# A change to a kernel

A Trainium2 kernel in raw Bass for eight cores. Each change is traced through the code before it is run; then its result is given, and at the end why.

## The inputs

The reference program's inputs, by name, type and shape, before any split over the cores:

~~~text
L0_attn_hidden_states: float32 [8, 2048, 1024]
L0_attn_ln1_g: float32 [1024]
L0_attn_ln1_b: float32 [1024]
L0_attn_ln2_g: float32 [1024]
L0_attn_ln2_b: float32 [1024]
L0_attn_q_U: float32 [1024, 16, 48]
L0_attn_q_V: float32 [16, 48, 64]
L0_attn_q_b: float32 [16, 64]
L0_attn_k_U: float32 [1024, 16, 48]
L0_attn_k_V: float32 [16, 48, 64]
L0_attn_k_b: float32 [16, 64]
L0_attn_v_U: float32 [1024, 16, 48]
L0_attn_v_V: float32 [16, 48, 64]
L0_attn_v_b: float32 [16, 64]
L0_attn_out_U: float32 [1024, 768]
L0_attn_out_V: float32 [768, 1024]
L0_attn_out_b: float32 [1024]
L0_attn_fc1_U: float32 [1024, 512]
L0_attn_fc1_V: float32 [512, 4096]
L0_attn_fc1_b: float32 [4096]
L0_attn_fc2_U: float32 [4096, 512]
L0_attn_fc2_V: float32 [512, 1024]
L0_attn_fc2_b: float32 [1024]
L0_ffn_W_r: float32 [1024, 1024]
L0_ffn_W_k: float32 [1024, 1024]
L0_ffn_W_v: float32 [1024, 1024]
L0_ffn_mu_r: float32 [1024]
L0_ffn_mu_k: float32 [1024]
~~~

## The kernel

This version passes the check below. Parts that the changes do not touch are left out, as marked.

~~~python
import numpy as np
from contextlib import ExitStack
import concourse.bass as bass
import concourse.mybir as mybir
from concourse.bass_utils import run_bass_kernel_spmd
F32 = mybir.dt.float32
BF16 = mybir.dt.bfloat16
AF = mybir.ActivationFunctionType
ALU = mybir.AluOpType
D = 1024
T = 2048
CH = 8
# ... lines 13 to 16 left out
NM = 6
# ... lines 18 to 20 left out
TB = 512
NT = 16
# ... lines 23 to 30 left out
def feat_chunks(A):
    A = np.ascontiguousarray(_f32(A))
    C, X = A.shape
    return np.ascontiguousarray(A.reshape(C // 128, 128, X).transpose(1, 0, 2).reshape(128, -1))
# ... lines 35 to 45 left out
def prep_host(inputs):
# ... lines 47 to 84 left out
    f1V = _f32(inputs["L0_attn_fc1_V"])
    g["fc1V"] = np.ascontiguousarray(
        f1V.reshape(4, 128, 4, 1024).transpose(1, 2, 0, 3).reshape(128, -1))
# ... lines 88 to 90 left out
    def add(name, arr):
        arr = _f32(arr)
        reg[name] = sum(c.shape[1] for c in cols)
        cols.append(arr)
# ... lines 95 to 108 left out
    def addb(name, arr):
        breg[name] = sum(c.shape[1] for c in bcols)
        bcols.append(_f32(arr))
# ... lines 112 to 146 left out
def build_program(host):
    nc = bass.Bass("TRN2", target_bir_lowering=False)
    es = ExitStack()
    def sem(name):
        return es.enter_context(nc.semaphore(name))
# ... lines 152 to 190 left out
    def at(name, cols, dtype, kb):
        return place(name, cols, dtype, R + int(kb * K))
    X = at("X", NT * D, F32, 0)
    f0, f3 = Ffn(), Ffn()
    wk0, wr0, wv0 = at("wk0", CH * D, BF16, 72), at("wr0", CH * D, BF16, 88), at("wv0", CH * D, BF16, 104)
    f0.zT = [at("zTa%d" % i, CH * TB, BF16, 120 + 8 * i) for i in range(2)]
    f0.XR = [at("XRa%d" % i, CH * TB, BF16, 136 + 8 * i) for i in range(2)]
    f0.XK = at("XKa", CH * TB, BF16, 152)
    f0.KA = at("KAa", CH * TB, BF16, 160)
    f0.krl = [at("krla%d" % i, 1024, BF16, 168 + 2 * i) for i in range(2)]
    f0.rt = [at("rta%d" % i, 1024, BF16, 172 + 2 * i) for i in range(2)]
    f0.tt = [at("tta%d" % i, 1024, F32, (176, 180, 192)[i]) for i in range(3)]
    zt = [at("zt%d" % i, D, BF16, 184 + 2 * i) for i in range(4)]
    x1T = [at("x1T%d" % b, CH * TB, BF16, (64, 0, 8, 16)[b]) for b in range(NB)]
    QK = [at("QK%d" % i, 2 * T, BF16, (24, 32, 128, 176)[i]) for i in range(4)]
    QS = [at("QS%d" % j, 2 * TB, BF16, 144 + 2 * j) for j in range(NB)]
    CN = [at("CN%d" % b, 6 * TB, BF16, (40, 48, 56, 160)[b]) for b in range(NB)]
    cs = [at("cs%d" % b, TB, BF16, (46, 54, 62, 166)[b]) for b in range(NB)]
    vU = at("vU", 2 * CH * VC, BF16, 72)
    qU = [at("qU%d" % i, 1024, BF16, (84.5, 184, 186)[i]) for i in range(3)]
    Wk = [at("Wk%d" % i, CH * 384, BF16, (120, 188)[i]) for i in range(2)]
    VA = [at("VA%d" % i, NT * 512, BF16, 88 + 16 * i) for i in range(2)]
    kUT = [at("kUT%d" % p, D, BF16, (126, 142, 128, 130, 126, 142, 194, 174)[p]) for p in range(NP)]
    kbB, qVP = at("kbB", NP * 128, BF16, 132), at("qVP", 2 * NM * 128, BF16, 120)
    kVT, qVTb = at("kVT", 1024, BF16, 136), at("qVTb", 1024, BF16, 138)
    Gs, vVT = at("Gs", 1024, BF16, 140), at("vVT", 1024, BF16, 194)
    AT = [at("AT%d" % i, 1024, BF16, 152 + 2 * i) for i in range(4)]
    ctt = [at("ctt%d" % i, TB, F32, 168 + 2 * i) for i in range(2)]
    cb = [at("cb%d" % i, TB, BF16, 172 + i) for i in range(2)]
    Wo = at("Wo", 6 * D, BF16, 0)
    oU = at("oU", CH * 768, BF16, 88)
    AoT = at("AoT", 6 * 768, BF16, 72)
    oB = at("oB", 6 * 128, BF16, 174)
# ... lines 224 to 243 stand in the diff
    f3.rt = [at("rtb%d" % i, 1024, BF16, 116 + 2 * i) for i in range(2)]
    f3.tt = [at("ttb%d" % i, 1024, F32, (8, 80)[i]) for i in range(2)]
    f0.x = lambda t: X[:, D * t:D * (t + 1)]
    f3.x = lambda t: S[t][:, :]
    f0.wk = lambda c, dk: wk0[:, 2048 * (dk // 2) + 256 * c + 128 * (dk % 2):][:, 0:128]
    f0.wr = lambda c: wr0[:, D * c:D * (c + 1)]
    f0.wv = lambda c: wv0[:, D * c:D * (c + 1)]
    f3.wk = lambda c, dk: wk3[dk // 4][:, 2048 * (dk // 2 % 2) + 256 * c + 128 * (dk % 2):][:, 0:128]
    f3.wr = lambda c: wr3[c // 4][:, D * (c % 4):D * (c % 4 + 1)]
    f3.wv = lambda c: wv3[c // 4][:, D * (c % 4):D * (c % 4 + 1)]
    with ExitStack() as ps:
        DB = [ps.enter_context(nc.psum_tensor("db%d" % i, [128, 2 * TB], F32)) for i in range(4)]
    with ExitStack() as ps:
        PT = [ps.enter_context(nc.psum_tensor("pt%d" % i, [128, 4 * TB], BF16)) for i in range(4)]
    with ExitStack() as ps:
        SD = ps.enter_context(nc.psum_tensor("sd", [128, 5 * TB], F32))
        CT = ps.enter_context(nc.psum_tensor("ct", [128, TB], F32))
        UB = [ps.enter_context(nc.psum_tensor("ub%d" % i, [128, TB], F32)) for i in range(2)]
    def scol(name, j=0):
        off = sreg[name] + j
        return csts[:, off:off + 1]
    nc.const_aps.register(F32, 0.0, scol("zero"))
    nc.const_aps.register(F32, 1.0, scol("one"))
    def bsl(name, j0, n):
        off = breg[name] + j0
        return bcst[:, off:off + n]
    def c3(t, n=TB):
        return t[:, :].rearrange("p (c t) -> p c t", t=n)
    def rows4(ap, b):
        return ap[TB * b:TB * (b + 1), :].rearrange("(k p) d -> p k d", p=128)
    d_const, d_bconst = sem("d_const"), sem("d_bconst")
    d_x = [sem("d_x%d" % t) for t in range(7)]
    d_wk = [sem("d_wkp%d" % p) for p in range(4)]
    d_wr, d_wv = sem("d_wr"), sem("d_wv")
    d_sp = [sem("d_sp%d" % b) for b in range(NB)]
    d_tr = [sem("d_tr%d" % i) for i in range(4)]
    d_hV = sem("d_hV")
    d_vU = [sem("d_vU%d" % i) for i in range(2)]
    d_qU = [sem("d_qU%d" % i) for i in range(3)]
    d_ku = [sem("d_ku%d" % p) for p in range(4)]
    d_sh = [sem("d_sh%d" % j) for j in range(NB)]
    d_oU, d_oV = sem("d_oU"), sem("d_oV")
    d_pk = [sem("d_pk%d" % b) for b in range(NB)]
    d_s = d_ku + d_qU + [sem("d_s%d" % t) for t in range(7, NT)]
    reloaded = [48 if t < 7 else 16 for t in range(NT)]
    d_acc = [sem("d_acc%d" % b) for b in range(NB)]
    d_f1U, d_f2V = sem("d_f1U"), sem("d_f2V")
    d_f1V = [sem("d_f1V%d" % q) for q in range(4)]
    d_f2U = [sem("d_f2U%d" % q) for q in range(4)]
    d_tu = [sem("d_tu%d" % i) for i in range(4)]
    d_out = sem("d_out")
    F0, F3 = FfnSems(sem, "f0"), FfnSems(sem, "f3")
    F0.z = sem("f0_z")
    def pe_k(pe, F, f, b, p):
        if p == 0:
            pe.wait_ge(F.xk, b + 1)
        if b:
            pe.wait_ge(F.sig if p % 2 == 0 else F.kv, 4 * (b - 1) + 3 + p // 2)
        for h in range(2):
            dk = 2 * p + h
            for c in range(CH):
                m = pe.matmul(DB[p][:, TB * h:TB * (h + 1)], f.wk(c, dk),
                              f.XK[:, TB * c:TB * (c + 1)], start=c == 0, stop=c == CH - 1)
        m.then_inc(F.k, 1)
    def pe_r(pe, F, f, b, t):
        if t == 0:
            pe.wait_ge(F.xr, b + 1)
        if t < 2:
            pe.wait_ge(F.relu, 4 * b + 1 + 2 * t)
        else:
            pe.wait_ge(F.sig, 4 * b + t - 1)
        XR = f.XR[b % 2]
        for c in range(CH):
            for h in range(2):
                m = pe.matmul(DB[2 * t % 4][:, TB * h:TB * (h + 1)],
                              XR[:, TB * c + 128 * t:TB * c + 128 * (t + 1)],
                              f.wr(c)[:, TB * h:TB * (h + 1)], start=c == 0, stop=c == CH - 1)
        m.then_inc(F.r, 1)
    def pe_v(pe, F, f, b, t):
        if t == 0:
# ... lines 324 to 378 left out
    def dve_mix_k(dve, F, f, b, kv=None):
        m0 = MIX * b
        Z, XK, XR = c3(f.zT[b % 2]), c3(f.XK), c3(f.XR[b % 2])
# ... lines 382 to 385 left out
        dve.tensor_tensor(XR[:, :, 1:TB], Z[:, :, 1:TB], Z[:, :, 0:TB - 1],
                          ALU.subtract).then_inc(F.mx, 1)
        m = dve.tensor_tensor(XR[:, :, 0:1], Z[:, :, 0:1], h0, ALU.subtract).then_inc(F.mx, 1)
# ... lines 389 to 395 left out
        for c in range(CH):
            m = dve.tensor_scalar(XK[:, c, :], XR[:, c, :], scol("muk", c), None, ALU.mult)
# ... lines 398 to 404 left out
    def dve_mix_r(dve, F, f, b, kv=None):
        m0 = MIX * b + 12
        Z, XR = c3(f.zT[b % 2]), c3(f.XR[b % 2])
        h0 = halo[b % 2][:, :].rearrange("p (c o) -> p c o", o=1)
        for c in range(CH):
            dve.tensor_scalar(XR[:, c, :], XR[:, c, :], scol("mur", c), None,
# ... lines 411 to 413 left out
        dve.tensor_tensor(XR[:, :, 1:TB], XR[:, :, 1:TB], Z[:, :, 0:TB - 1],
                          ALU.add)._wait_ge(F.mx, m0 + 8).then_inc(F.mx, 1)
        dve.tensor_tensor(XR[:, :, 0:1], XR[:, :, 0:1], h0,
                          ALU.add)._wait_ge(F.mx, m0 + 9).then_inc(F.xr, 1)
    groups = [("A", 1), ("A", 2), ("B", 0), ("A", 3), ("B", 1), ("B", 2), ("B", 3)]
# ... lines 419 to 429 left out
    def act_sd_a(act, b, k=None):
        if b == 0:
            act_sd(act, F0, mvA, sdA, k, k + 1, k + 1)
        else:
            act_sd(act, F0, mvA, sdA, 4 * b, 4 * b + 4, 4 * (group("A", b) + 2))
# ... lines 435 to 479 left out
    def act_z(act, kind, b, ks):
        g = group(kind, b)
        rs, nm, t0 = (rsA, nmA, 0) if kind == "A" else (rzB, nnB, 16)
        for k in ks:
# ... lines 484 to 488 left out
            if kind == "A":
# ... lines 490 to 494 left out
    def sp_tr(sp, kind, b):
        g = group(kind, b)
        dst = c3(f0.zT[b % 2] if kind == "A" else x1T[b])
        if kind == "A" and b >= 2:
# ... lines 499 to 512 left out
    def sp_phase0(sp):
# ... lines 514 to 516 left out
        sp_tr(sp, "A", 1)
        sp_x(sp, 2)
        sp_x(sp, 3)
        for b in range(NB - 1):
            if b + 2 < NB:
                sp_tr(sp, "A", b + 2)
# ... lines 523 to 526 left out
    def pe_phase0(pe):
# ... lines 528 to 534 left out
        for b in range(NB):
# ... lines 536 to 548 left out
            for t in range(4):
                if b == NB - 1 and t == 1:
                    pe.wait_ge(u_ev, len(early))
                pe_v(pe, F0, f0, b, t)
    def act_phase0(act):
# ... lines 554 to 558 left out
        for b in range(NB):
            for p in range(4):
                act_relu(act, F0, f0, b, p)
            if b < NB - 1:
# ... lines 563 to 565 left out
                act_z(act, "A", b + 1, range(4))
# ... lines 567 to 584 left out
    def dve_phase0(dve):
# ... lines 586 to 608 left out
        for k in range(4):
            dve.wait_ge(d_tr[k], 16 * (group("A", 1) + 1))
# ... lines 611 to 613 left out
        for b in range(1, NB - 1):
# ... lines 615 to 623 left out
            for k in range(4):
                dve.wait_ge(d_tr[k], 16 * (group("A", b + 1) + 1))
# ... lines 626 to 633 left out
            if p == 2:
                dve_stats_b(dve, b - 1, 3)
        dve_rs_b(dve, b - 1)
        for i, u in enumerate(early):
            dve_unit(dve, u)
            if i in (3, 8):
                dve_aff1(dve, i // 8)
        dve_aff1(dve, b - 1)
        for t in range(4):
            dve_kv(dve, F0, f0, b, t)
            if t == 3:
                dve_beta(dve, 0)
            if t:
                dve_stats_b(dve, b, t - 1)
        for u in prelude[:2]:
            dve_unit(dve, u)
        dve_stats_b(dve, NB - 1, 3)
        for u in prelude[2:4]:
            dve_unit(dve, u)
        dve_rs_b(dve, NB - 1)
        for u in prelude[4:]:
            dve_unit(dve, u)
    F0.hz = sem("f0_hz")
    STEPS = 20
    def step_of(p, j, n):
        return STEPS * p + j * (j + 1) + n
    early = [("G", 0), ("G", 1), ("kb",), ("Wk", 0, 0), ("Wk", 0, 1), ("cc",)] + [
# ... lines 661 to 667 stand in the diff
        return {"Q": CH, "K": CH, "V": CH, "W": 6, "ob": 6, "bo": 6, "fb": 4}.get(u[0], 1)
    def cost(u):
        return {"V": 392, "Wk": 512, "A": 512, "ob": 400, "bo": 512, "fb": 800}.get(u[0], 512) + 6.0
    def room(g, ratio):
        j = [j for j in range(NB) if g % STEPS >= j * (j + 1)][-1]
        n = g % STEPS - j * (j + 1)
        cols = 1024 if n < 2 * j else 896 if n == 2 * j else 384
        return ratio * (4 * cols + 210.0) - (2 * cols + 500.0)
    def fill(jobs, first, last, ratio):
        long, short = ([x for x in jobs if (matmuls(x[2]) == 1) == k] for k in (False, True))
        left, cur, i = 0.0, None, 0
        for g in range(first, last + 1):
            left += room(g, ratio(g))
            tail = min([x for x in short if x[0] <= g], key=lambda x: x[1], default=None)
            if tail and left < cost(tail[2]) and g < tail[1]:
                tail = None
            if tail:
                left -= cost(tail[2])
            while left > 0 or (cur and due <= g) or any(x[1] <= g for x in long):
                if cur is None:
                    ready = [x for x in long if x[0] <= g]
                    if not ready:
                        left = 0.0
                        break
                    x = min(ready, key=lambda x: x[1])
                    long.remove(x)
                    cur, due, i = x[2], x[1], 0
                n = matmuls(cur) - i
                if due > g:
                    n = min(n, max(1, round(left / cost(cur))))
                slots[g].append((cur, i, i + n))
                i += n
                left -= n * cost(cur)
                if i == matmuls(cur):
                    assert g <= due, (cur, g, due)
                    cur = None
            if tail:
                assert g <= tail[1], (tail, g)
                short.remove(tail)
                slots[g].append((tail[2], 0, 1))
        assert not long and not short and cur is None, (long, short, cur)
    def chunk_jobs(m):
        since = (0, 11, STEPS, 2 * STEPS, 3 * STEPS, 4 * STEPS)[m]
        first = (0, 1, 2, 4, 5, 6)[m]
        return [(since, step_of(first, j, 0) - 3, (kind, m, j)) for j in range(NB) for kind in "KQ"]
    fill([(0, 1, u) for u in block_units(1)], 0, 1, lambda g: 5.0)
    fill([(2, 5, u) for u in block_units(2)], 2, 5, lambda g: 2.6)
    fill([(6, 11, u) for u in block_units(3)], 6, 11, lambda g: 1.75)
    jobs = [j for m in range(1, NM) for j in chunk_jobs(m)]
    jobs += [(STEPS + 2 * (2 * p + h - 8), STEPS + 2 * (2 * p + h - 8) + 3, ("Wk", p, h))
# ... lines 718 to 727 stand in the diff
    starts = [(u, True, True) for u in early + prelude] + [
        (u, i == 0, n == matmuls(u)) for s in slots for u, i, n in s]
    on_bank, opened = [None, None], None
    for u, first, last in starts:
        if first:
            if opened is not None:
                k = 1 - unit_bank[opened]
            else:
                k = min(range(2), key=lambda k: unit_no.get(on_bank[k], -1))
            unit_bank[u], unit_prev[u] = k, on_bank[k]
            on_bank[k] = u
            if not last:
                opened = u
        if last:
            unit_no[u] = len(unit_no)
            if opened == u:
                opened = None
    NU = len(unit_no)
    u_pe, u_ev = sem("u_pe"), sem("u_ev")
    a_qk, a_exp, a_msk, a_av = sem("a_qk"), sem("a_exp"), sem("a_msk"), sem("a_av")
    c_tr, c_rc, c_mu, c_n = sem("c_tr"), sem("c_rc"), sem("c_mu"), sem("c_n")
    v_one, v_kb, v_b, v_w, v_sc = sem("v_one"), sem("v_kb"), sem("v_b"), sem("v_w"), sem("v_sc")
    f_b2, f_g2 = sem("f_b2"), sem("f_g2")
    def done(*u):
        return unit_no[u] + 1
    def merged_for(n):
        return (1, 2, 3, 5, 6, 7)[n]
    def pe_unit(pe, u, i0=0, i1=None):
# ... lines 756 to 759 left out
        if i0 == 0:
            if unit_prev[u]:
                pe.wait_ge(u_ev, done(*unit_prev[u]))
# ... lines 763 to 785 left out
        elif kind == "Wk":
            p = u[1]
            if u[2] == 0:
                pe.wait_ge(d_ku[p % 4], 16 * (p // 4 + 1))
                if p == 0:
                    pe.wait_ge(u_ev, done("G", 1))
# ... lines 792 to 795 left out
        elif kind in ("Q", "K"):
# ... lines 797 to 799 left out
            if kind == "K":
                if j == 0 and i0 == 0:
                    pe.wait_ge(u_ev, done("Wk", merged_for(n_), 1))
# ... lines 803 to 821 left out
        elif kind == "A":
            jc = u[1]
            if jc == 0 and u[2] == 0:
                pe.wait_ge(d_oU, 96)
# ... lines 826 to 831 left out
        elif kind == "ob":
# ... lines 833 to 837 left out
        elif kind == "fb":
            if i0 == 0:
                pe.wait_ge(d_f1U, 64)
# ... lines 841 to 848 left out
        elif kind == "bo":
            if u[1] == 0 and i0 == 0:
                pe.wait_ge(d_oV, 96)
                pe.wait_ge(u_ev, done("ob"))
# ... lines 853 to 865 left out
    def dve_unit(dve, u):
# ... lines 867 to 887 left out
        elif kind in ("Q", "K"):
# ... lines 889 to 893 left out
            else:
                if n == 0 and j == 0:
                    dve.wait_ge(u_ev, done("kb"))
# ... lines 897 to 907 left out
        elif kind == "A":
# ... lines 909 to 911 left out
        elif kind == "ob":
            m = dve.tensor_copy(oB[:, :].rearrange("p (j e) -> p j e", e=128),
                                bank[:, 0:6].unsqueeze(2).to_broadcast([128, 6, 128]))
        elif kind == "fb":
            m = dve.tensor_copy(pbias[:, :], bank[:, 0:4])
        elif kind == "bo":
# ... lines 918 to 923 left out
        m._wait_ge(u_pe, g + 1).then_inc(u_ev, 1)
        if kind == "fb":
# ... lines 926 to 929 left out
    def dve_beta(dve, g):
        dve.wait_ge(u_ev, done("Wk", 4 * g + 3, 1))
        v4 = vU[:, CH * VC * g:CH * VC * (g + 1)].rearrange("p (c h e) -> p c h e", h=8, e=RQ + 1)
        dve.tensor_copy(v4[:, :, :, RQ], WB[g][:, :].rearrange("p (c h) -> p c h", h=8))._wait_ge(
            d_vU[g], 64 if g else 16).then_inc(v_b, 1)
    def va4(g, j):
        return VA[g][:, 2048 * j:2048 * (j + 1)].rearrange("p (t e) -> p t e", e=32)
    def act_w(act, g, j):
        v4 = va4(g, j)[:, :, HQ]
        act.activation(v4, v4, AF.Exp, scale=0.125)._wait_ge(
            u_ev, done("V", g, 4 * j + 3)).then_inc(v_w, 1)
# ... lines 941 to 964 left out
    def pe_qk(pe, p, j, i):
# ... lines 966 to 982 left out
        m.then_inc(a_qk, 1)
    def act_exp(act, p, j, i):
# ... lines 985 to 987 left out
        if split(q):
            for s in range(2):
# ... lines 990 to 992 left out
                if s == 0:
                    m._wait_ge(a_qk, q + 1)
        else:
            b0 = TB * sd_bank(q, 0)
            act.activation(c3(AT[q % 4])[:, :, off:TB],
                           SD[:, b0:b0 + 2 * TB].rearrange("p (s t) -> p s t", t=TB)[:, :, off:TB],
                           AF.Exp, scale=0.125)._wait_ge(a_qk, q + 1).then_inc(a_exp, 1)
# ... lines 1000 to 1042 left out
    def pieces(p):
        out = []
        for q in range(4):
            r0 = 96 * p + HQ * q
            n = min(HQ, 128 - r0 % 128)
            out.append((q, 0, r0, n))
            if n < HQ:
                out.append((q, n, r0 + n, HQ - n))
# ... lines 1051 to 1059 left out
    def head_rows(n):
        out, r = [], 128 * n
        while r < 128 * (n + 1):
            k = min(RQ - r % RQ, 128 * (n + 1) - r)
            out.append((r // RQ, r % RQ, r % 128, k))
            r += k
        return out
    def moves(n):
        return sum(len(head_rows(i)) for i in range(n))
    def sp_shift(sp, n, j):
        sp.wait_ge(u_ev, max(done("Q", n, j), done("K", n, j)))
        if n == 0 and j == 0:
            for b in (1, 2):
                sp.wait_ge(d_sp[b], 16)
                sp.wait_ge(F0.z, 4 * group("B", b) + 4)
        if n == 2 and j == 0:
            sp.wait_ge(F0.add, 16)
        if n >= 3 and j == 0:
            sp.wait_ge(a_qk, 40 * (head_rows(n)[-1][0] // 2 - 3))
        for h, i, r, k in head_rows(n):
            q0 = 64 * (h % 2) + i
            sp.dma_start(
                QK[h // 2 % 4][q0:q0 + k, :].rearrange("p (a t) -> p a t", a=2)[:, :, TB * j:TB * (j + 1)],
                QS[j][r:r + k, :].rearrange("p (a t) -> p a t", a=2)).then_inc(d_sh[j], 16)
    def sp_phase1(sp):
        for g in range(STEPS * NP + NORM):
            for u, i0, i1 in slots[g] if g < STEPS * NP else []:
                if u[0] == "Q" and i1 == CH:
                    sp_shift(sp, u[1], u[2])
            for k in range(32):
# ... lines 1090 to 1096 stand in the diff
                for n in range(2 * (j + 1)):
                    yield p, j, n
    def pe_phase1(pe):
        for u in prelude:
            pe_unit(pe, u)
        before = None
        for p, j, n in steps():
            pe_qk(pe, p, j, 2 * n)
            pe_qk(pe, p, j, 2 * n + 1)
            for u, i0, i1 in slots[step_of(p, j, n)]:
                pe_unit(pe, u, i0, i1)
            if before:
                pe_av(pe, before[0], before[1], 2 * before[2])
                pe_av(pe, before[0], before[1], 2 * before[2] + 1)
            before = (p, j, n)
        pe_av(pe, before[0], before[1], 2 * before[2])
        pe_av(pe, before[0], before[1], 2 * before[2] + 1)
    v_end = {u[1:]: g for g, s in enumerate(slots) for u, i0, i1 in s if u[0] == "V" and i1 == CH}
    def weighed(g, lag):
        return [(u[0], u[1] // 4) for u, e in v_end.items() if u[1] % 4 == 3 and e + lag[u[0]] == g]
    def act_phase1(act):
        for p, j, n in steps():
            g = step_of(p, j, n)
            for v in weighed(g, (1, 99999)):
                act_w(act, *v)
            act_exp(act, p, j, 2 * n)
            act_exp(act, p, j, 2 * n + 1)
            for v in weighed(g, (99999, 1)):
                act_w(act, *v)
    def dve_ends(dve, g):
        for k in range(32):
            if last_step[k] + INV == g:
                dve_inv(dve, k)
    def dve_norms(dve, g):
        for k in range(32):
            if last_step[k] + NORM == g:
                dve_norm(dve, k)
    v_first = min(g for g, s in enumerate(slots) for u, i0, i1 in s if u[:2] == ("V", 1))
    def dve_phase1(dve):
        for p, j, n in steps():
            g = step_of(p, j, n)
            for u, i0, i1 in slots[g]:
                if i1 == matmuls(u):
                    dve_unit(dve, u)
            dve_ends(dve, g)
            for v in ([(0, 0)] if g == 0 else weighed(g, (1, 99999))):
                dve_w(dve, *v, 0)
                dve_w(dve, *v, 1)
            if g == v_first - 1:
                dve_beta(dve, 1)
            if g == 3:
                dve_aff1(dve, NB - 1)
            dve_mask(dve, p, j, 2 * n)
            dve_mask(dve, p, j, 2 * n + 1)
            for i in range(2):
# ... lines 1152 to 1159 stand in the diff
    def pool_kut(pool, p):
        pool.dma_start(kUT[p][:, :], dram["kUT"][:, D * p:D * (p + 1)]).then_inc(d_ku[p % 4], 16)
    def pool_qu(pool, n):
        if n >= 3:
            pool.wait_ge(u_pe, done("Q", n - 3, NB - 1))
        pool.dma_start(qU[n % 3][:, :], dram["qU"][:, 1024 * n:1024 * (n + 1)]).then_inc(d_qU[n % 3], 16)
    def pool_vu(pool, g, i=None):
        w0, n = CH * VC * g, CH * VC
        sl = slice(w0, w0 + n) if i is None else slice(w0 + n // 4 * i, w0 + n // 4 * (i + 1))
        pool.dma_start(vU[:, sl], dram["vU"][:, sl]).then_inc(d_vU[g], 16)
    def act_va(act, g):
        act.wait_ge(d_bconst, 16)
        v4 = VA[g][:, :].rearrange("p (t e) -> p t e", e=32)
        act.activation(v4[:, :, HQ:32],
                       bsl("vpad", 0, 32 - HQ).unsqueeze(1).to_broadcast([128, 256, 32 - HQ]),
                       AF.Identity)._wait_ge(F0.r if g == 0 else F0.v, 16).then_inc(v_one, 1)
    def pool_phase0(pool):
        pool.wait_ge(d_x[1], 16)
        for p in range(4):
            pool.dma_start(wk0[:, 2048 * p:2048 * (p + 1)],
                           dram["wkT"][:, 2048 * p:2048 * (p + 1)]).then_inc(d_wk[p], 16)
        for i in range(2):
            pool.dma_start(wr0[:, 4096 * i:4096 * (i + 1)],
                           dram["wrT"][:, 4096 * i:4096 * (i + 1)]).then_inc(d_wr, 16)
        pool.dma_start(X[:, 4 * D:8 * D].rearrange("p (k d) -> p k d", d=D),
                       rows4(x_in, 1)).then_inc(d_x[4], 16)
        for i in range(2):
# ... lines 1187 to 1189 left out
        for b in range(NB):
            for t in range(4):
                if b == 2 and t == 0:
                    pool.wait_ge(F0.r, 12)
                    for k in range(4):
                        pool.wait_ge(d_tr[k], 16 * (group("A", 3) + 1))
# ... lines 1196 to 1216 left out
    def pool_at(pool, p, i):
        pool.wait_ge(a_qk, 40 * p + i)
    def pool_f1v(pool, q, i):
        pool.dma_start(f1V[q][:, 1024 * i:1024 * (i + 1)],
                       dram["fc1V"][:, 4096 * q + 1024 * i:4096 * q + 1024 * (i + 1)]).then_inc(d_f1V[q], 16)
    def pool_phase1(pool):
# ... lines 1223 to 1227 left out
        for n in (1, 2):
            pool_at(pool, 0, 4 + 8 * (n - 1))
            pool_qu(pool, n)
        for p in range(4, 8):
            pool_at(pool, 0, 18 + 4 * (p - 4))
            pool_kut(pool, p)
        for i in range(4):
            pool_at(pool, 1, 4 + 6 * i)
            pool_vu(pool, 1, i)
        pool_at(pool, 1, 30)
        pool.dma_start(bo_bc[:, :], dram["outb_row"].partition_broadcast(128)).then_inc(d_bconst, 16)
        pool.dma_start(fb_bc[:, :], dram["fc2b_row"].partition_broadcast(128)).then_inc(d_bconst, 16)
        for n in range(3, NM):
            pool_qu(pool, n)
            if n == 4:
                pool.wait_ge(u_pe, done("Wk", 7, 1))
                pool.dma_start(vVT[:, :], dram["vVT"]).then_inc(d_hV, 16)
        pool.wait_ge(a_av, 160)
        for i in range(6):
            pool_at(pool, 4, 4 + 2 * i)
            pool.dma_start(oU[:, 1024 * i:1024 * (i + 1)],
                           dram["outU"][:, 1024 * i:1024 * (i + 1)]).then_inc(d_oU, 16)
        for jc in range(2):
            pool_at(pool, 4, 16 + 2 * jc)
            pool.dma_start(oVp[jc][:, :], dram["outV"][:, D * jc:D * (jc + 1)]).then_inc(d_oV, 16)
        for i in range(4):
            pool_at(pool, 4, 20 + 2 * i)
            pool.dma_start(f1U[:, 1024 * i:1024 * (i + 1)],
                           dram["fc1U"][:, 1024 * i:1024 * (i + 1)]).then_inc(d_f1U, 16)
        pool.wait_ge(u_pe, done("Q", NM - 1, 0))
        for jc in range(2, 6):
# ... lines 1259 to 1270 stand in the diff
    m_p2a, m_p2d, m_op, m_o, m_fb = sem("m_p2a"), sem("m_p2d"), sem("m_op"), sem("m_o"), sem("m_fb")
    first_jobs = ([("OP", t) for t in range(8)] + [("F", 0, 0), ("F", 0, 1)]
                  + [("OP", t) for t in range(8, 12)] + [("F", 1, 0), ("F", 1, 1)]
                  + [("OP", t) for t in range(12, 16)] + [("F", 2, 0), ("F", 2, 1)])
    def mlp_jobs():
        for b in range(NB):
            yield ("H", b, 0)
            yield ("H", b, 1)
            if b:
                yield ("O", b - 1, 0)
                yield ("O", b - 1, 1)
            for i in range(16):
                yield ("A", b, i)
                if i + 2 < 16:
                    if b and i in (1, 2):
                        yield ("O", b - 1, i + 1)
                    yield ("H", b, i + 2)
            if b == 0:
                yield ("F", 3, 0)
                yield ("F", 3, 1)
    job_db, job_prev, in_db = {}, {}, [None] * 4
    for n, u in enumerate(first_jobs):
        job_db[u], job_prev[u] = n % 4, in_db[n % 4]
        in_db[n % 4] = u
    n = 0
    acc_prev = in_db[2:4]
    for u in mlp_jobs():
        if u[0] != "A":
# ... lines 1299 to 1312 left out
    def pe_job(pe, u):
        if job_prev[u]:
            pe.wait_ge(*job_out(job_prev[u]))
        elif u[0] == "OP":
# ... lines 1317 to 1320 left out
            if u[1] == 3:
                pe.wait_ge(u_ev, NU)
        bank, kind = DB[job_db[u]], u[0]
        if kind == "OP":
# ... lines 1325 to 1328 left out
            if t == 0:
                pe.wait_ge(u_ev, NU)
# ... lines 1331 to 1337 left out
        elif kind == "F":
# ... lines 1339 to 1344 left out
            for h in range(2):
                pc = 2 * u[2] + h
                for c in range(CH):
                    m = pe.matmul(bank[:, TB * h:TB * (h + 1)],
                                  f1U[:, 512 * c + 128 * pc:512 * c + 128 * (pc + 1)],
                                  x2T[b % 2][:, TB * c:TB * (c + 1)], start=c == 0, stop=c == CH - 1)
            m.then_inc(m_f, 1)
        elif kind == "H":
# ... lines 1353 to 1357 left out
            for e in range(2):
                ic = 2 * i + e
                for pc in range(4):
                    m = pe.matmul(bank[:, TB * e:TB * (e + 1)],
                                  f1V[ic // 8][:, 1024 * pc + 128 * (ic % 8):1024 * pc + 128 * (ic % 8 + 1)],
                                  P1[b][:, TB * pc:TB * (pc + 1)], start=pc == 0, stop=pc == 3)
            m.then_inc(m_h, 1)
        else:
            b, t = u[1], u[2]
            if t == 0:
                pe.wait_ge(m_p2a, b + 1)
                pe.wait_ge(m_p2d, b + 1)
                if b == 0:
                    pe.wait_ge(d_f2V, 64)
            for p2 in range(4):
                for h in range(2):
                    m = pe.matmul(bank[:, TB * h:TB * (h + 1)],
                                  P2[:, TB * p2 + 128 * t:TB * p2 + 128 * (t + 1)],
                                  f2V[:, D * p2 + TB * h:D * p2 + TB * (h + 1)],
                                  start=p2 == 0, stop=p2 == 3)
            m.then_inc(m_op, 1)
    def pe_acc(pe, b, i):
        if i == 0:
            if b == 0:
                pe.wait_ge(*job_out(acc_prev[0]))
                pe.wait_ge(*job_out(acc_prev[1]))
            else:
                pe.wait_ge(m_p2a, b)
                pe.wait_ge(m_p2d, b)
        if b == 0 and i % 4 == 0:
            pe.wait_ge(d_f2U[i // 4], 128)
        pe.wait_ge(m_g, 2 * (16 * b + i + 1))
        for e in range(2):
            ic = 2 * i + e
            for p2 in range(4):
                m = pe.matmul(DB[2 + p2 // 2][:, TB * (p2 % 2):TB * (p2 % 2 + 1)],
                              f2U[ic // 8][:, 512 * (ic % 8) + 128 * p2:512 * (ic % 8) + 128 * (p2 + 1)],
                              HM[i % 4][:, TB * e:TB * (e + 1)], start=ic == 0, stop=ic == 31)
        m.then_inc(m_a, 1)
    def pe_phase2(pe):
        for u in first_jobs:
            pe_job(pe, u)
        for u in mlp_jobs():
            if u[0] == "A":
                pe_acc(pe, u[1], u[2])
            else:
                pe_job(pe, u)
        for i in range(2):
            pe.wait_ge(d_wk[i], 32)
        for p in range(2):
            pe.wait_ge(*job_out(in_db[p]))
            pe_k(pe, F3, f3, 0, p)
        for t in range(4):
            pe_job(pe, ("O", NB - 1, t))
        for p in range(2, 4):
            pe.wait_ge(m_o, 13 + p)
            pe_k(pe, F3, f3, 0, p)
    def act_zu(act, n, wait, t, rs, nm):
        if n >= 4:
            act.wait_ge(d_tu[n % 4], 16 * (n // 4))
        elif n >= 2:
# ... lines 1419 to 1444 left out
    def act_phase2(act):
        act_op_sd(act, 0)
        for t in range(NT):
# ... lines 1448 to 1450 left out
            if t == NT - 1:
                act_p1(act, 2, [0])
            act_zu(act, t, (o_nm, t + 1), t, rsC, nmC)
            if border:
                act_p1(act, t // 4 - 1, [1] if t == NT - 1 else [0, 1])
                if t + 1 < NT:
                    act_op_sd(act, t + 1)
        for b in range(NB):
            for i in range(16):
# ... lines 1460 to 1462 left out
                if b == 3 and i in (6, 7, 8, 9):
                    act_zu(act, NT + i - 6, (F3.nm, 1), i - 6, rsD, nmD)
# ... lines 1465 to 1468 left out
    def dve_hs(dve, t):
        if t == 0:
            dve.wait_ge(u_ev, done("bo", 1))
        dve.scalar_tensor_tensor(S[t][:, :], S[t][:, :], rzB[:, t:t + 1], bo_bc[:, :], ALU.mult,
                                 ALU.add)._wait_ge(d_s[t], reloaded[t]).then_inc(o_hs, 1)
    def dve_op(dve, t):
        dve.wait_ge(o_hs, t + 1)
        dve.scalar_tensor_tensor(S[t][:, :], DB[job_db[("OP", t)]][:, :], nnB[:, t:t + 1],
                                 S[t][:, :], ALU.add, ALU.add)._wait_ge(o_pe, t + 1).then_inc(o_h, 1)
        for k in range(2):
            dve.bn_stats(st6[:, 12 * (t % 4) + 6 * k:12 * (t % 4) + 6 * k + 6],
                         S[t][:, TB * k:TB * (k + 1)])._wait_ge(o_h, t + 1).then_inc(o_bn, 1)
        dve.bn_aggr(mvC[:, 2 * t:2 * t + 2], st6[:, 12 * (t % 4):12 * (t % 4) + 12])._wait_ge(
            o_bn, 2 * t + 2).then_inc(o_ag, 1)
    def dve_op_rs(dve, t):
        dve.reciprocal(rsC[:, t:t + 1], sdC[:, t:t + 1])._wait_ge(o_sd, t + 1).then_inc(o_rs, 1)
        dve.scalar_tensor_tensor(nmC[:, t:t + 1], mvC[:, 2 * t:2 * t + 1], -1.0, rsC[:, t:t + 1],
                                 ALU.mult, ALU.mult)._wait_ge(o_rs, t + 1).then_inc(o_nm, 1)
    def dve_out(dve, b, t):
        n = 4 * b + t
        dve.wait_ge(m_fb, n + 1)
        dve.tensor_tensor(S[n][:, :], DB[job_db[("O", b, t)]][:, :], S[n][:, :],
                          ALU.add)._wait_ge(m_op, n + 1).then_inc(m_o, 1)
    def dve_stats_d(dve, b):
        for t in range(4 * b, 4 * b + 4):
            dve.wait_ge(m_o, t + 1)
            dve_bn(dve, F3, S[t][:, :], mvD[:, 2 * t:2 * t + 2], t, t % 4)
    def dve_phase2(dve):
        for t in range(NT):
            dve_op(dve, t)
            if t and t not in (8, 12):
# ... lines 1500 to 1508 stand in the diff
                    dve_out(dve, b - 1, t)
                dve_stats_d(dve, b - 1)
            if b == 3:
                dve_rs(dve, F3, mvD, sdD, rsD, nmD, 0, 12)
                for i in range(4):
                    dve.wait_ge(d_tu[i], 16 * 5)
                dve.wait_ge(m_h, 56)
                dve.memset(halo[0][:, :], 0.0).then_inc(F3.hz, 1)
                dve.wait_ge(F3.hz, 1)
                dve.wait_ge(m_a, 52)
                dve_mix_k(dve, F3, f3, 0)
                dve_mix_r(dve, F3, f3, 0)
            dve.tensor_copy(P2[:, 2 * TB:4 * TB], DB[3][:, :])._wait_ge(
                m_a, 16 * (b + 1)).then_inc(m_p2d, 1)
        for t in range(4):
            dve_out(dve, NB - 1, t)
            if t % 2 == 0:
# ... lines 1526 to 1536 stand in the diff
    def sp_zu(sp, n, dst):
        sp.wait_ge(o_z, n + 1)
        sp.dma_start_transpose(dst, zu[n % 4][:, :]).then_inc(d_tu[n % 4], 16)
    def sp_phase2(sp):
# ... lines 1541 to 1546 stand in the diff
        sp.wait_ge(m_h, 52)
        for k in range(4):
            sp_zu(sp, NT + k, c3(f3.zT[0])[:, :, 128 * k:128 * (k + 1)])
    def pool_acc(pool, b):
        for t in range(4 * b, 4 * b + 4):
            pool.wait_ge(o_z, t + 1)
            pool.dma_start(S[t][:, :], xs[128 * t:128 * (t + 1), :],
                           accum_op=ALU.add).then_inc(d_acc[b], 16)
    def pool_f2u(pool, q):
        pool.wait_ge(o_pe, 4 * q + 4)
# ... lines 1557 to 1575 stand in the diff
        for i in range(4):
            pool.dma_start(f2V[:, D * i:D * (i + 1)], dram["fc2V"][:, D * i:D * (i + 1)]).then_inc(d_f2V, 16)
        for b in range(NB):
            pool_acc(pool, b)
        for t in range(NT):
            pool.wait_ge(d_acc[t // 4], 64)
            pool.tensor_tensor(S[t][:, :], S[t][:, :], fb_bc[:, :], ALU.add).then_inc(m_fb, 1)
        pool.wait_ge(m_f, 8)
        for i in range(2):
            pool.dma_start(wk3[i][:, :], dram["wkT"][:, 4 * D * i:4 * D * (i + 1)]).then_inc(d_wk[i], 16)
        pool.wait_ge(m_h, 32)
        for i in range(2):
            pool.dma_start(wr3[i][:, :], dram["wrT"][:, 4 * D * i:4 * D * (i + 1)]).then_inc(d_wr, 16)
        pool.wait_ge(m_h, 64)
        for i in range(2):
            pool.dma_start(wv3[i][:, :], dram["wvT"][:, 4 * D * i:4 * D * (i + 1)]).then_inc(d_wv, 16)
    e_v, e_kv, e_add = sem("e_v"), sem("e_kv"), sem("e_add")
    def pe_v_last(pe):
        pe.wait_ge(F3.kv, 14)
        for h in range(2):
            for c in range(CH):
                m = pe.matmul(DB[3][:, TB * h:TB * (h + 1)],
                              f3.KA[:, TB * c + 384:TB * c + 512],
                              f3.wv(c)[:, TB * h:TB * (h + 1)], start=c == 0, stop=c == CH - 1)
            m.then_inc(e_v, 1)
    def dve_last(dve):
        for n in range(12, 15):
            tt = f3.tt[n % 2]
# ... lines 1604 to 1608 left out
            dve.scalar_tensor_tensor(tt[:, :], DB[2 * (n % 4) % 4 + 1][:, :], 0.5, f3.rt[n % 2][:, :],
# ... lines 1610 to 1614 left out
        for h in range(2):
            sl = slice(TB * h, TB * (h + 1))
            dve.scalar_tensor_tensor(f3.tt[1][:, sl], DB[3][:, sl], 0.5, f3.rt[1][:, sl], ALU.mult,
                                     ALU.mult)._wait_ge(e_v, h + 1).then_inc(e_kv, 1)
            dve.tensor_tensor(S[15][:, sl], S[15][:, sl], f3.tt[1][:, sl],
                              ALU.add)._wait_ge(e_kv, h + 1).then_inc(e_add, 1)
    def pe_phase3(pe):
        for b in range(NB):
            if b:
                for p in range(4):
                    pe_k(pe, F3, f3, b, p)
            if b == 0:
                pe.wait_ge(d_wr, 64)
            for t in range(4):
                pe_r(pe, F3, f3, b, t)
            if b == 0:
                pe.wait_ge(d_wv, 64)
            for t in range(3 if b == NB - 1 else 4):
                pe_v(pe, F3, f3, b, t)
        pe_v_last(pe)
    def act_phase3(act):
        for b in range(NB):
            act_relu(act, F3, f3, b, 0)
            act_relu(act, F3, f3, b, 1)
            if b < NB - 1:
                for k in range(4):
                    act_zu(act, NT + 4 * (b + 1) + k, (F3.nm, 2 if b == 2 else 1), 4 * (b + 1) + k, rsD, nmD)
            act_relu(act, F3, f3, b, 2)
            act_relu(act, F3, f3, b, 3)
            for t in range(4):
                act_sig(act, F3, f3, b, t)
                if b == 0 and t == 1:
                    act_sd(act, F3, mvD, sdD, 12, 16, 16)
    def dve_phase3(dve):
        for b in range(NB):
            for p in range(2 if b == 0 else 0, 4):
                dve_sq(dve, F3, f3, b, p)
            if b == 0:
                dve_stats_d(dve, NB - 1)
            if b < NB - 1:
                for i in range(4):
                    dve.wait_ge(d_tu[i], 16 * (b + 6))
                dve_mix_k(dve, F3, f3, b + 1)
                dve_mix_r(dve, F3, f3, b + 1)
            if b == 0:
                dve_rs(dve, F3, mvD, sdD, rsD, nmD, 12, 16)
            if b < NB - 1:
                for t in range(4):
                    dve_kv(dve, F3, f3, b, t)
        dve_last(dve)
    def pool_phase3(pool):
        for b in range(NB - 1):
            for t in range(4):
                pool_add(pool, F3, f3, b, t)
    def sp_phase3(sp):
        for b in range(NB):
            if b < NB - 1:
# ... lines 1672 to 1675 left out
                for k in range(4):
                    sp_zu(sp, NT + 4 * (b + 1) + k,
                          c3(f3.zT[(b + 1) % 2])[:, :, 128 * k:128 * (k + 1)])
            for t in range(4 * b, min(4 * b + 4, NT - 1)):
# ... lines 1680 to 1684 left out
        for h in range(2):
            sp.wait_ge(e_add, 4 + h)
            sp.dma_start(x_out[128 * (NT - 1):, TB * h:TB * (h + 1)],
                         S[NT - 1][:, TB * h:TB * (h + 1)]).then_inc(d_out, 16)
# ... lines 1689 to 1723 left out
def kernel(**inputs):
# ... lines 1725 to 1728 left out
    for c in range(8):
        m = {k: host[k] for k in WTENSORS}
        m["x_in"] = np.ascontiguousarray(x[c])
        in_maps.append(m)
    res = run_bass_kernel_spmd(nc, in_maps, core_ids=list(range(8)))
    return np.stack([np.asarray(res.results[c]["x_out"]) for c in range(8)], axis=0)
~~~

## The check

Each version is built for the chip and then run in the instruction-level simulator with its race detector on. The run must end, and the outputs must be finite and agree with the reference within bounds. A version can fail by a data race, a semaphore race, a deadlock, NaN or inf, wrong values, a read of memory that it has not written, or a refusal by the build. The simulator fills memory that was never written with NaN and refuses most reads of bytes that still belong to an earlier tile.

## Change 1, to the kernel above

~~~diff
--- before.py
+++ after.py
@@ -224,20 +224,20 @@
     oVp = [at("oV%d" % i, D, BF16, (100, 102, 64, 66, 68, 70)[i]) for i in range(6)]
     S = [at("S%d" % t, D, F32, kb) for t, kb in enumerate(
         (12, 16, 20, 24, 28, 32, 36, 136, 140, 144, 148, 84, 88, 92, 96, 100))]
-    x2T = [at("x2T%d" % i, CH * TB, BF16, (128, 152)[i]) for i in range(2)]
+    x2T = [at("x2T%d" % i, CH * TB, BF16, (176, 152)[i]) for i in range(2)]
     P1 = [at("P1%d" % b, 4 * TB, BF16, 104 + 4 * b) for b in range(NB)]
     f1U = at("f1U", CH * 512, BF16, 120)
-    f1V = [at("f1V%d" % q, 4 * 1024, BF16, (184, 176, 64, 72)[q]) for q in range(4)]
+    f1V = [at("f1V%d" % q, 4 * 1024, BF16, (184, 128, 64, 72)[q]) for q in range(4)]
     f2U = [at("f2U%d" % q, CH * 512, BF16, (40, 48, 56, 160)[q]) for q in range(4)]
     f2V = at("f2V", 4 * D, BF16, 0)
     HM = [at("HM%d" % i, 1024, BF16, (8, 10, 80, 82)[i]) for i in range(4)]
     P2 = at("P2", 4 * TB, BF16, 168)
     zu = [at("zu%d" % i, D, BF16, (192, 194, 172, 174)[i]) for i in range(4)]
-    wk3 = [at("wk3%d" % i, 4 * D, BF16, (128, 152)[i]) for i in range(2)]
+    wk3 = [at("wk3%d" % i, 4 * D, BF16, (176, 152)[i]) for i in range(2)]
     wr3 = [at("wr3%d" % i, 4 * D, BF16, (120, 104)[i]) for i in range(2)]
     wv3 = [at("wv3%d" % i, 4 * D, BF16, 64 + 8 * i) for i in range(2)]
     f3.zT = [at("zTb%d" % i, CH * TB, BF16, (184, 160)[i]) for i in range(2)]
-    f3.XR = [at("XRb%d" % i, CH * TB, BF16, (176, 56)[i]) for i in range(2)]
+    f3.XR = [at("XRb%d" % i, CH * TB, BF16, (128, 56)[i]) for i in range(2)]
     f3.XK = at("XKb", CH * TB, BF16, 40)
     f3.KA = at("KAb", CH * TB, BF16, 48)
     f3.krl = [at("krlb%d" % i, 1024, BF16, 112 + 2 * i) for i in range(2)]
@@ -661,7 +661,7 @@
         ("Wk", p, h) for p in range(1, 4) for h in range(2)]
     prelude = [("K", 0, 0), ("Q", 0, 0)] + [("V", 0, t) for t in range(4)]
     slots = [[] for _ in range(STEPS * NP)]
-    RATIO = (1.4, 1.18, 1.15, 1.15, 1.1, 1.09, 1.08, 1.05)
+    RATIO = (1.4, 1.18, 1.15, 1.15, 1.1, 1.09, 1.05, 0.97)
     def block_units(j):
         return [("K", 0, j), ("Q", 0, j)] + [("V", 0, t) for t in range(4 * j, 4 * j + 4)]
     def matmuls(u):
@@ -718,10 +718,10 @@
              for p in range(4, 8) for h in range(2)]
     jobs += [(STEPS * 2, step_of(4, t // 4, 0) - 4, ("V", 1, t)) for t in range(NT)]
     merge = [("A", jc, h) for jc in range(6) for h in range(2)] + [("ob",), ("bo", 0), ("bo", 1), ("fb",)]
-    since = {"A": STEPS * 4 + 14, "ob": STEPS * 5 + 18, "bo": STEPS * 6, "fb": STEPS * 6 + 6}
+    since = {"A": STEPS * 4 + 14, "ob": STEPS * 5 + 18, "bo": STEPS * 6 + 5, "fb": STEPS * 6 + 6}
     for i, u in enumerate(merge):
-        g = since[u[0]] + (2 * i if u[0] == "A" else 5 * u[1] if u[0] == "bo" else 0)
-        jobs.append((g, g + (6 if u[0] == "A" else 12), u))
+        g = since[u[0]] + (2 * i if u[0] == "A" else 2 * u[1] if u[0] == "bo" else 0)
+        jobs.append((g, g + {"A": 6, "ob": 5, "bo": 8}.get(u[0], 12), u))
     jobs += [(STEPS * 6 + 10, STEPS * 8 - 2, ("W", hc, h)) for hc in range(6) for h in range(2)]
     fill(jobs, 11, STEPS * 8 - 2, lambda g: RATIO[g // STEPS])
     unit_no, unit_bank, unit_prev = {}, {}, {}
@@ -1090,7 +1090,7 @@
                 if last_step[k] + NORM == g:
                     sp_pack(sp, k)
     INV, NORM = 1, 2
-    HS = STEPS * 7 + 8
+    HS = {STEPS * 6 + 17 + 3 * t // 2: t for t in range(NT - 1)}
     def steps():
         for p in range(NP):
             for j in range(NB):
@@ -1152,8 +1152,8 @@
                 for v in weighed(g, (99999, 2 + i)):
                     dve_w(dve, *v, i)
             dve_norms(dve, g)
-            if HS <= g < HS + 8:
-                dve_hs(dve, g - HS)
+            if g in HS:
+                dve_hs(dve, HS[g])
         for g in range(STEPS * NP, STEPS * NP + NORM):
             dve_ends(dve, g)
             dve_norms(dve, g)
@@ -1259,12 +1259,13 @@
             pool_at(pool, 5, 2 * jc)
             pool.dma_start(oVp[jc][:, :], dram["outV"][:, D * jc:D * (jc + 1)]).then_inc(d_oV, 16)
         pool.wait_ge(u_pe, done("Q", NM - 1, NB - 1))
-        for i in range(4):
-            pool_at(pool, 6, 8 + 3 * i)
-            pool_f1v(pool, 0, i)
         for t in range(NT - 1):
-            pool_at(pool, 7, 2 + 2 * t)
+            pool_at(pool, 6, 16 + 2 * t) if t < 12 else pool_at(pool, 7, 2 * (t - 12))
             pool_reload(pool, t)
+        for q in range(2):
+            for i in range(4):
+                pool_at(pool, 7, 6 + 8 * q + 2 * i)
+                pool_f1v(pool, q, i)
     o_hs, o_pe, o_h, o_z = sem("o_hs"), sem("o_pe"), sem("o_h"), sem("o_z")
     o_bn, o_ag, o_sd, o_rs, o_nm = sem("o_bn"), sem("o_ag"), sem("o_sd"), sem("o_rs"), sem("o_nm")
     m_f, m_p1, m_h, m_g, m_a = sem("m_f"), sem("m_p1"), sem("m_h"), sem("m_g"), sem("m_a")
@@ -1500,9 +1501,8 @@
                 dve_op_rs(dve, t - 1)
             if t in (7, 11, 15):
                 dve_op_rs(dve, t)
-            if t in (7, 11):
-                for i in range(1, 5):
-                    dve_hs(dve, t + i)
+            if t == 7:
+                dve_hs(dve, NT - 1)
         for b in range(NB):
             if b:
                 for t in range(4):
@@ -1526,11 +1526,11 @@
                 dve_sq(dve, F3, f3, 0, t // 2)
     F3.hz = sem("f3_hz")
     def pool_reload(pool, t):
-        if t == 0:
-            pool.wait_ge(u_ev, done("ob"))
-        if t == 9:
+        if t == 7:
             for j in range(NB):
                 pool.wait_ge(d_sh[j], 16 * moves(NM))
+        if t == 12:
+            pool.wait_ge(u_ev, max(done("ob"), done("A", 5, 1)))
         if t == NT - 1:
             pool.wait_ge(u_pe, NU)
         pool.dma_start(S[t][:, :], xs[128 * t:128 * (t + 1), :]).then_inc(d_s[t], 16)
@@ -1541,6 +1541,8 @@
         for t in range(NT):
             if t % 4 == 0 and t >= 8:
                 sp.wait_ge(m_f, 2 * (t // 4 - 2) + 2)
+            if t == 0:
+                sp.wait_ge(a_qk, 320)
             if t == 4:
                 sp.wait_ge(a_av, 320)
             sp_zu(sp, t, c3(x2T[t // 4 % 2])[:, :, 128 * (t % 4):128 * (t % 4 + 1)])
@@ -1557,19 +1559,18 @@
         for i in range(4):
             pool.wait_ge(d_tu[i], 16 * (q + 1))
         for i in range(8):
+            if q < 2 and i >= 2:
+                pool.wait_ge(d_f2U[q], 16 * (i - 1))
             pool.dma_start(f2U[q][:, 512 * i:512 * (i + 1)],
                            dram["fc2U"][:, 4096 * q + 512 * i:4096 * q + 512 * (i + 1)]).then_inc(
                                d_f2U[q], 16)
     def pool_phase2(pool):
         pool_reload(pool, NT - 1)
-        pool.wait_ge(a_qk, 320)
         pool_f2u(pool, 0)
-        for i in range(4):
-            pool_f1v(pool, 1, i)
-        for q in (1, 2):
-            pool_f2u(pool, q)
+        pool_f2u(pool, 1)
         for i in range(4):
             pool_f1v(pool, 2, i)
+        pool_f2u(pool, 2)
         pool_f2u(pool, 3)
         for i in range(4):
             pool_f1v(pool, 3, i)
~~~

### Trace

1. The hunks, in diff order.
 - Placement: `x2T[0]` and `wk3[0]` go from 128 to 176; `f1V[1]` and `XRb[0]` go from 176 to 128.
 - `RATIO`: the last two entries fall to 1.05 and 0.97.
 - `merge` jobs: `bo` starts at 125 and 127; dues become ob +5, bo +8.
 - `HS` becomes a dict of steps, and `dve_phase1` calls `dve_hs(dve, HS[g])` for t = 0..14.
 - `pool_phase1`: reloads move before `f1V`, and `f1V[1]` joins the phase.
 - `dve_phase2`: only `dve_hs(dve, NT - 1)` remains, at t == 7.
 - `pool_reload`: the `d_sh` wait moves to t = 7; the `ob` wait moves to t = 12 with `("A", 5, 1)` added.
 - `sp_phase2`: a wait `a_qk` 320 is added at t = 0.
 - `pool_f2u`: waits on `d_f2U[q]` are added inside the issue loop; `pool_phase2` is reordered and loses `a_qk` 320.

2. Placement: does `x2T[0]` at 176..184 overwrite a live QK? `QK[3]` holds 176..184 and serves p = 7 last. There are 40 `pe_qk` per p, so 8·40 = 320 increments, and `sp.wait_ge(a_qk, 320)` precedes the first transpose. `f1V[1]` at 128..136 covers `QK[2]`, last read for p = 6, finished at `a_qk` 280; its first load is `pool_at(pool, 7, 14)` = 294. `f1U` ends at 128 and `S7` begins at 136, so neither neighbour overlaps.

3. Later tenants: `wk3[0]` is loaded after `pool.wait_ge(m_f, 8)`, when all eight F jobs have read x2T. `XRb[0]` is written by `dve_mix_k` after `m_h` 56. H jobs number 16 per block, so 56 is block 3 through i = 7; `f1V[1]` serves ic 8..15, i = 4..7. That value covers exactly the last reader.

4. Scheduling: can `fill` fail an assertion? Any long job with `x[1] <= g` forces the loop, each trip taking at least one matmul even with negative `left`. ob: 118 to 123; bo 0: 125 to 133; bo 1: 127 to 135. A jobs are short, with dues 100, 102, ..., 122, two apart, and are forced at their due. W jobs, due 158, are forced in the last step. Lower ratios move work later but leave nothing over.

5. HS keys are 137 + 3t//2: t = 0 gives 137, t = 1 138, t = 7 147, t = 12 155, t = 14 158. All differ and lie below 160. `dve_hs(0)` waits for `done("bo", 1)` on the engine that produces it; that unit is evacuated by step 135, earlier in the same queue.

6. Could DVE starve at `dve_hs`? At step 137 (j = 3, i = 10 and 11) no tile is masked; DVE's last masks were those of step 131, so PE has done qk through 131, `a_qk` at least 264. Reload 0 needs 40·6 + 16 = 256. t = 11 at step 153, last masks at step 151: 304 against 278. t = 14 at step 158: 318 against 284. Before that, pool waits for Q(5, 3), due 120 + 12 − 3 = 129. None of these waits on DVE's own later work.

7. Reload targets against older tenants.
 - `S0`..`S2` (12..24) lie over x1T[2] and x1T[3]; the only printed fence for these is `done("Q", NM - 1, NB - 1)`, and the bodies reading x1T are left out.
 - `S3`..`S6` lie over QK0 and QK1, read until 200 and 240, under 256.
 - `S7`..`S10` cover 136..152, where QS sits at 144; the `d_sh` wait at t = 7 asks for every shift.
 - `S11` (84..88) covers the vU tail and qU[0], used by V and Q units already past.
 - `S12`..`S14` cover oU (88..100); the `u_ev` wait on both ob and A(5, 1) fences them.
 - Semaphores: `d_ku` and `d_qU` reach 32, then 48, which matches `reloaded`.

8. `dve_hs(15)` at t = 7 precedes `dve_op(15)`, and `o_hs` counts in order. `pool_reload(15)` waits only for `u_pe` NU and comes first in `pool_phase2`, so no cycle shows.

9. The removed `a_qk` 320 in `pool_phase2` guarded `f1V[1]` at 176. `f1V[2]` (64..72) over oVp and `f1V[3]` (72..80) over AoT follow the `u_pe` NU wait of reload 15. `pool_f2u(0)` waits `o_pe` 4, after phase 1. OP and F jobs need no f1V, so the reordering does not block them.

10. `pool_f2u`, q = 0, run by hand. i = 0 and i = 1 issue two DMAs, each `.then_inc(d_f2U[q], 16)`, with nothing between. At i = 2: `pool.wait_ge(d_f2U[q], 16 * (i - 1))`, that is 16, with both DMAs in flight. Which increment meets it? The Trainium skill's DMA page states that each of 16 engines posts its own +1, and that with two DMAs in flight on one semaphore a wait for the first's total can be met by increments of the second. 16 may be all of DMA 0, all of DMA 1, or a mixture.

11. The middle trip i = 4 waits for 48 with up to 64 issued; the last, i = 7, waits for 96 with up to 112 issued. Each intermediate wait leaves one DMA's worth of increments above the threshold. Does issue order on the pool queue settle it? The same page says nothing orders DMAs across engines and completion is not FIFO.

12. Does any data depend on those waits? The consumer, `pe.wait_ge(d_f2U[i // 4], 128)`, takes the full total of eight DMAs, so values stay right. The throttle waits still can be met by different increments, on q = 0 and q = 1, in every run. The printed waits on other DMA groups ask for full totals (`d_f1U` 64, `d_oU` 96, `d_acc` 64), use a semaphore per slot, or ask for the total issued up to then (`d_bconst` 16), so this shape is new here.

13. Weighing: placement, schedule, reload fences and deadlock questions close on printed lines, apart from the unseen unit bodies. The in-loop `d_f2U[q]` waits are ambiguous on every schedule and come early in phase 2. The forecast is a semaphore race reported at `pool_f2u`; the remaining doubt is whether the detector objects to a throttle that guards no data.

Verdict before the run: it fails with a semaphore race (chance of passing: 28 in 100).

### Result

The version failed with a semaphore race.

~~~text
SemaphoreRace: Pool (I-10366) waits for semaphore $162 d_f2U0 >= 16, which can be met by Pool (I-10364) (incremented it to 16) and also by Pool (I-10365) (incremented it to 32): on hardware the wait may pass after either.
~~~

## Trying a fix

Step 10 found it: at i = 2 the wait for `d_f2U0` >= 16 follows I-10364 and I-10365, either of which can meet it. Every throttle must count all DMAs issued; waiting per pair does so, keeping two in flight, for both q = 0 and 1, without new semaphores.

~~~diff
--- before.py
+++ after.py
@@ -1560,6 +1560,6 @@
             pool.wait_ge(d_tu[i], 16 * (q + 1))
         for i in range(8):
-            if q < 2 and i >= 2:
-                pool.wait_ge(d_f2U[q], 16 * (i - 1))
+            if q < 2 and i in (2, 4, 6):
+                pool.wait_ge(d_f2U[q], 16 * i)
             pool.dma_start(f2U[q][:, 512 * i:512 * (i + 1)],
                            dram["fc2U"][:, 4096 * q + 512 * i:4096 * q + 512 * (i + 1)]).then_inc(
~~~

The waits become 32, 64 and 96, each the full total of the DMAs issued so far; the next pair is issued only after the wait, so no uncounted increment can meet it. The total stays 8 · 16 = 128, which `pe_acc` awaits. The DMAs do not depend on Pool's later work, so no cycle arises. What remains is a hidden second fault among the moved tiles, reloads or unseen unit bodies; the printed fences there appear sound. Chance of passing: 85 in 100.

The patched version passed the check.

The run confirms that the race is gone and shows no second fault; the patched version was not run on a chip. It cures the fault with more order than needed: DMA 2 now also waits for DMA 1, so the overlap across pairs is given up. "Every throttle must count all DMAs issued" is too wide: it need count only those on its own semaphore, and of these it may leave out any whose increments are ordered after the wait or after the increments that the wait counts. "keeping two in flight" is at most two on each `d_f2U[q]`, none of them just after a wait.

## Why change 1 failed

A wait on a semaphore that several unordered DMAs raise is safe when it asks for the full total issued there, or when every increment it leaves out is ordered after the wait or after the increments that it counts. The Trainium skill's DMA page gives the ground: the engines finish independently. Before the change `pool_f2u` had no wait between its eight DMAs, and only the full 128 was awaited.

By the code, a chip would give right data even in the failing version, since the DMAs write disjoint slices; an early pass only loosens the throttle (not run).

The trace in hindsight. Step 10 decided it, and step 11's 48 of 64 and 96 of 112 recount correctly. Step 12 rightly found that no data depends on those waits. Step 13's doubt, whether the detector objects to a throttle that guards no data, is settled: it does. Step 7 rested on left-out bodies for the x1T readers. The patched version keeps every placement, schedule and reload order that steps 2 to 9 examined, and it passed the same check.

To carry over. When a throttle wait is added inside a loop that issues DMAs on one semaphore, compare its threshold with the total already issued there: if more has been issued than the wait asks for, and nothing orders the surplus increments after the counted ones, different DMAs can meet it.
